# A change to a kernel

A Trainium2 kernel in raw Bass. Each change is traced through the code before it is run; then its result is given, and at the end why.

## The inputs

The reference program's inputs, by name, type and shape:

~~~text
L0_attn_x: float32 [4, 512, 128]
L0_attn_Wq: float32 [128, 128]
L0_attn_bq: float32 [128]
L0_attn_Wk: float32 [128, 128]
L0_attn_bk: float32 [128]
L0_attn_Wv: float32 [128, 128]
L0_attn_bv: float32 [128]
L0_attn_Wl: float32 [128, 128]
L0_attn_bl: float32 [128]
L0_attn_Wo: float32 [128, 128]
L0_attn_bo: float32 [128]
L0_ffn_W_r: float32 [128, 128]
L0_ffn_W_k: float32 [128, 128]
L0_ffn_W_v: float32 [128, 128]
L0_ffn_mu_r: float32 [128]
L0_ffn_mu_k: float32 [128]
~~~

## The kernel

This version passes the check below. Parts that the changes do not touch are left out, as marked.

~~~python
import concourse.bass as bass
from concourse import mybir
from contextlib import ExitStack
def sandwich_kernel(nc, x, Wq, bq, Wk, bk, Wv, bv, Wl, bl, Wo, bo, W_r, W_k, W_v, mu_r, mu_k, out):
    fp32 = mybir.dt.float32
    bf16 = mybir.dt.bfloat16
    u32 = mybir.dt.uint32
    ALU = mybir.AluOpType
    ACT = mybir.ActivationFunctionType
    AX = mybir.AxisListType
    ds = bass.ds
    NB, T, E = x.shape
    H = 16
    D = E // H
    P = 128
    NT = T // P
    GH = 4
    NG = H // GH
    BLK = NG * NT
    LEAD = 6
    PARTS = 3
    ROWS = PARTS * PARTS * D
    KEXP = ROWS + PARTS
    PAD = 64
    QUAD = 32
    SCALE = float(D) ** -0.5
# ... lines 27 to 29 left out
    with ctx:
        def sb(name, shape, dt=fp32):
            return ctx.enter_context(nc.sbuf_tensor(name, shape, dt))
        def pb(name, shape, dt=fp32):
            return ctx.enter_context(nc.psum_tensor(name, shape, dt))
        def sem(name):
            return ctx.enter_context(nc.semaphore(name))
        q_scr = nc.dram_tensor("q_scr", [NB, PARTS, D, H, T], bf16, kind="Internal").ap()
        k_scr = nc.dram_tensor("k_scr", [NB, D, PARTS, H, T], bf16, kind="Internal").ap()
# ... lines 39 to 42 left out
        w_T = sb("w_T", [P, 5, E])
        T_WK, T_WV, T_WR, T_WKF, T_WVF = range(5)
# ... lines 45 to 54 left out
        one = sb("one", [P, 1])
# ... lines 56 to 58 left out
        warm = sb("warm", [P, T], bf16)
# ... lines 60 to 65 left out
        xhT = sb("xhT", [P, 2, T])
        qf = sb("qf", [P, T])
        qr = sb("qr", [P, T])
        qp = sb("qp", [P, 2, PARTS, T], bf16)
        kf = sb("kf", [P, T])
        kr = sb("kr", [P, T])
        kp = sb("kp", [P, 2, PARTS, T], bf16)
        v_st = sb("v_st", [P, NB, NT * H * D])
        QS = [sb(f"QS{g}", [P, GH, T], bf16) for g in range(NG)]
        KS = [sb(f"KS{g}", [P, GH, T], bf16) for g in range(NG)]
        Vg = sb("Vg", [P, NG, NT, GH, QUAD])
        mx = sb("mx", [P, 2, GH * NT])
        mr = sb("mr", [P, 2, GH * NT])
        MC = GH * NT
        mm = sb("mm", [P, P], bf16)
        mmT = sb("mmT", [PARTS * MC, P], bf16)
        pT = sb("pT", [P, 2, GH, T])
        o_sb = sb("o_sb", [P, T])
        rsum = sb("rsum", [P, NT, GH])
        oq = sb("oq", [P, NT, H, D])
        oT = sb("oT", [P, T])
# ... lines 87 to 99 left out
        nm_1 = sb("nm_1", [P, NT])
        nb_1 = sb("nb_1", [P, NT])
        x1h = sb("x1h", [P, NT, E])
        xs = sb("xs", [P, 1 + T])
        dx = sb("dx", [P, T])
        xr = sb("xr", [P, T])
        xk = sb("xk", [P, T])
# ... lines 107 to 113 stand in the diff
        ve_f = sb("ve_f", [P, NT])
        rs_f = sb("rs_f", [P, NT])
        nm_f = sb("nm_f", [P, NT])
        nb_f = sb("nb_f", [P, NT])
        zf = sb("zf", [P, NT, E])
        out_sb = sb("out_sb", [P, NT, E])
# ... lines 120 to 123 left out
        psA = pb("psA", [P, 2, 2, T])
        psB = pb("psB", [P, 2, T])
        psO = pb("psO", [P, T])
        psM = pb("psM", [P, T])
        psM_b = psM[:, :].bitcast(bf16)
# ... lines 129 to 136 left out
        s_wtc = sem("s_wtc")
# ... lines 138 to 159 left out
        k_tak = sem("k_tak")
        k_r1 = sem("k_r1")
        k_p1 = sem("k_p1")
        k_p2 = sem("k_p2")
        v_rdy = sem("v_rdy")
        v_tak = sem("v_tak")
# ... lines 166 to 171 stand in the diff
        a_max = sem("a_max")
        m_p0 = sem("m_p0")
        m_r1 = sem("m_r1")
        m_p1 = sem("m_p1")
        m_p2 = sem("m_p2")
        m_rdy = sem("m_rdy")
# ... lines 178 to 204 left out
        x1T_tak = sem("x1T_tak")
        d_rdy = sem("d_rdy")
        xk_rdy = sem("xk_rdy")
        xr_rdy = sem("xr_rdy")
        kf_rdy = sem("kf_rdy")
        kf_tak = sem("kf_tak")
# ... lines 211 to 218 stand in the diff
        f_ve = sem("f_ve")
        f_rs = sem("f_rs")
        f_nm = sem("f_nm")
        f_nb = sem("f_nb")
        f_z = sem("f_z")
        out_rdy = sem("out_rdy")
# ... lines 225 to 239 left out
        z_1st = sem("z_1st")
        z_1ve = sem("z_1ve")
        z_1rs = sem("z_1rs")
        z_1h = sem("z_1h")
        z_xT = sem("z_xT")
        z_xs = sem("z_xs")
# ... lines 246 to 255 stand in the diff
        z_fve = sem("z_fve")
        z_frs = sem("z_frs")
        z_fc = sem("z_fc")
        z_out = sem("z_out")
        z_wr = sem("z_wr")
        z_bank = {"on": (psA[:, 0, 0, :], psA[:, 0, 1, :]), "oT": (psA[:, 1, 0, :], psA[:, 1, 1, :]),
                  "y": (psB[:, 0, :], psB[:, 1, :]), "x1T": (psM[:, :], psO[:, :])}
        z_bank.update({"r": z_bank["on"], "kf": z_bank["oT"], "f": z_bank["y"]})
        def z_cols(u):
            return slice(HALF * P * u, HALF * P * (u + 1))
        def z_tiles(u):
            return range(HALF * u, HALF * (u + 1))
        JOBS = [("F", "on-1", on_tak, NG, 0), ("M", "m1", m_tak, NG, 2), ("F", "oT", oT_tak, 1, 0),
                ("F", "y", y_tak, 1, 0), ("N", "on0", on_tak, NG, 1), ("M", "m2", m_tak, NG, 3),
                ("F", "x1T", x1T_tak, 1, 0), ("N", "on1", on_tak, NG, 2), ("M", "m3", m_tak, NG, 4),
                ("F", "r", r_tak, 1, 0), ("F", "kf", kf_tak, 1, 0), ("F", "f", f_tak, 1, 0),
                ("L", "m4", m_tak, NG, 5), ("N", "on2", on_tak, NG, 3)]
        PE_AT = {"on-1": (2, 1), "m1": (2, 4), "oT": (3, 0), "y": (3, 3), "on0": (5, 1), "m2": (6, 2),
                 "x1T": (8, 4), "on1": (9, 1), "m3": (10, 3), "r": (10, 4), "kf": (11, 3),
                 "f": (13, 0), "m4": (14, 3), "on2": (15, 0)}
        ACT_AT = {"o-1": (1, 1), "m1": (3, 0), "oT": (3, 1), "o0": (5, 0), "m2": (7, 0), "x1T": (9, 0),
                  "o1": (9, 0), "m3": (10, 1), "r": (11, 0), "kf": (12, 0), "o2": (13, 0),
# ... lines 278 to 284 stand in the diff
            have = [j for j in JOBS if not (first and j[0] == "F") and not (last and j[0] == "L")]
            at = [j[1] for j in have].index(job)
            if not at:
                return (m_tak, 1) if first else (on_tak, b * NG - 1)
            _, _, taken, a, c = have[at - 1]
            return taken, b * a + c
# ... lines 291 to 293 left out
        def score_bank(n, i, last):
            if last and n >= TAIL and i >= 2:
                return psA[:, 0, i - 2, :]
# ... lines 297 to 299 left out
        def _(sp):
            def load_x(b):
                sp.dma_start(x_all[:, b, :].rearrange("p (t c) -> p t c", t=NT),
                             x[b, :, :].rearrange("(t p) c -> p t c", p=P)).then_inc(s_xin[b], 16)
            load_x(0)
            for i, w in ((WK, Wk), (WV, Wv), (WL, Wl), (WQ, Wq)):
                sp.dma_start(w_in[:, i, :], w[:, :]).then_inc(s_w[i], 16)
            load_x(1)
            for i, v in ((V_BQ, bq), (V_BK, bk), (V_BV, bv), (V_BL, bl), (V_MR, mu_r), (V_MK, mu_k)):
                sp.dma_start(vec[:, i:i + 1], v.rearrange("(p a) -> p a", a=1)).then_inc(s_vec, 16)
            sp.dma_start(bo_row[:, :], bo.rearrange("(a n) -> a n", a=1)).then_inc(s_vec, 16)
            def write_part(b, i, scr, parts, made, written):
                sp.wait_ge(made, 2 * b + 2 if i == 0 else b + 1)
                sp.dma_start(scr.rearrange("d h n -> h d n"), parts[:, b % 2, i, :])\
                    .then_inc(written[b], 16)
            def write_q(b, i):
                write_part(b, i, q_scr[b, i, :, :, :], qp, (q_tak, q_p1, q_p2)[i], q_wr)
            def write_k(b, i):
                write_part(b, i, k_scr[b, :, i, :, :], kp, (k_tak, k_p1, k_p2)[i], k_wr)
            def write_parts(b):
# ... lines 320 to 325 stand in the diff
                             src.rearrange("a i d h n -> (a i d) (h n)").unsqueeze(1)
                             .broadcast_to([PARTS * D, PARTS, GH * T])).then_inc(ld[g], 16)
            def load_k(b, g):
                src = k_scr[ds(b, 1), :, :, GH * g:GH * (g + 1), :]
                for i in range(PARTS):
                    r = PARTS * D * i
                    sp.dma_start(KS[g][r:r + PARTS * D, :, :].rearrange("p h n -> p (h n)"),
                                 src.rearrange("a d j h n -> (a d j) (h n)")).then_inc(ld[g], 16)
            def put_maxima(n, g):
                sp.wait_ge(m_tak, n + 1)
                sp.dma_start(QS[g][ROWS:KEXP, :, :].rearrange("p h n -> p (h n)"),
                             mmT[:, :]).then_inc(m_in, 16)
            def store(b):
                sp.wait_ge(out_rdy, b + 1)
                sp.dma_start(out[ds(b, 1), :, :].rearrange("a (t p) c -> (a p) t c", p=P),
                             out_sb[:, :, :]).then_inc(out_wr, 16)
            for b in range(2, NB):
                load_x(b)
            for i in range(PARTS):
                write_k(0, i)
# ... lines 346 to 354 stand in the diff
            load_q(0, 1)
            for i in range(1, PARTS):
                write_q(1, i)
                write_k(1, i)
            for g in range(2, NG):
                load_k(0, g)
                load_q(0, g)
# ... lines 362 to 364 left out
            for b in range(1, NB):
                sp.wait_ge(q_wr[b], 16 * PARTS)
                sp.wait_ge(k_wr[b], 16 * PARTS)
            def batch(b, first, last):
                for g in range(NG):
                    if g < NG - 1 or not last:
                        put_maxima(b * NG + (g + 1), (g + 1) % NG)
                    if not last:
                        sp.wait_ge(b_rdy, b * (BLK * GH) + GH * NT * (g + 1))
                        load_q(b + 1, g)
                        load_k(b + 1, g)
# ... lines 376 to 378 left out
            with sp.Fori(1, NB - 1) as i:
                batch(i, False, False)
            batch(NB - 1, False, True)
            for u in range(2):
                sp.wait_ge(z_out, u + 1)
                sp.dma_start(out[NB - 1, z_cols(u), :].rearrange("(t p) c -> p t c", p=P),
                             out_sb[:, HALF * u:HALF * (u + 1), :]).then_inc(z_wr, 16)
            sp.wait_ge(out_wr, 16 * (NB - 1))
            sp.wait_ge(z_wr, 16 * 2)
        @block.gpsimd
        def _(pool):
# ... lines 390 to 398 left out
            for dst, value in ((neghalf, -0.5), (eps, EPS), (one, 1.0), (minus, -1.0)):
                last = nc.gpsimd.memset(dst[:, :], value)
            link(last)
            def copy(dst, src, free):
                return nc.gpsimd.tensor_tensor(dst, src, one[:, :].broadcast_to([P, free]), ALU.mult)
            def rstd_x(b):
                pool.wait_ge(x_st, (b + 1) * (2 * NT))
                nc.gpsimd.tensor_tensor(ve_x[:, b, :], mv_x[:, b, :, 1], eps[:, :],
                                        ALU.add).then_inc(x_ve, 1)
                pool.wait_ge(x_ve, b + 1)
                nc.gpsimd.tensor_tensor(rs_x[:, b, :], ve_x[:, b, :], neghalf[:, :],
                                        ALU.pow).then_inc(x_rs, 1)
            def scale_and_shift(b, stats, mv, ve, rs, nm, nb, v_sem, r_sem, m_sem, b_sem):
                pool.wait_ge(stats, (b + 1) * (2 * NT))
                nc.gpsimd.tensor_tensor(ve[:, :], mv[:, :, 1], eps[:, :], ALU.add).then_inc(v_sem, 1)
                nc.gpsimd.tensor_tensor(nm[:, :], mv[:, :, 0], minus[:, :], ALU.mult).then_inc(m_sem, 1)
# ... lines 415 to 418 left out
                nc.gpsimd.tensor_tensor(nb[:, :], nm[:, :], rs[:, :], ALU.mult).then_inc(b_sem, 1)
# ... lines 420 to 430 left out
            def v_group(b, g, first):
# ... lines 432 to 434 left out
                nc.gpsimd.tensor_tensor(Vg[:, g, :, :, 0:D], v[:, :, GH * g:GH * (g + 1), :],
                                        one[:, :].unsqueeze(2).unsqueeze(3).broadcast_to([P, NT, GH, D]),
                                        ALU.mult).then_inc(vg_rdy, 1)
            def split_maxima(n, g):
# ... lines 439 to 442 left out
                copy(mm[:, 0:MC], m, MC).then_inc(m_p0, 1)
# ... lines 444 to 446 left out
                copy(mm[:, MC:2 * MC], r, MC).then_inc(m_p1, 1)
# ... lines 448 to 450 left out
            def pad(g):
                nc.gpsimd.memset(KS[g][PAD:KEXP, :, :].rearrange("p h n -> p (h n)").bitcast(u32),
# ... lines 453 to 455 left out
            rstd_x(0)
            pool.wait_ge(x_rs, 1)
            for g in range(NG):
                pad(g)
            link(nc.gpsimd.memset(ones_row[:, :], 1.0))
            rstd_x(1)
            pool.wait_ge(x_rs, 2)
            link(nc.gpsimd.memset(mm[:, :], 0.0))
# ... lines 464 to 471 stand in the diff
            split_qk(2)
            split_maxima(0, 0)
            split_qk(3)
            def batch(b, first, last):
                if not first:
                    v_group(b, NG - 1, False)
# ... lines 478 to 486 left out
                if not first:
                    scale_and_shift(b - 1, x1_st, mv_1, ve_1, rs_1, nm_1, nb_1, x1_ve, x1_rs, x1_nm,
                                    x1_nb)
                    normalise_rows(b - 1, x1, x1h, rs_1, nb_1, x1_nb, x1_h, None)
                    subtract_previous(b - 1)
                if not last:
# ... lines 493 to 499 stand in the diff
                    split_maxima(b * NG + 4, 0)
                if not first:
                    finish(b - 1)
            def normalise_rows(e, src, dst, rs, nb, shifts, done, before):
                pool.wait_ge(shifts, e + 1)
                if before is not None and later(e):
                    pool.wait_ge(before, e)
                nc.gpsimd.tensor_tensor(idle_p[:, :], one[:, :], one[:, :], ALU.mult)
                for t in range(NT):
                    last = nc.gpsimd.tensor_scalar(dst[:, t, :], src[:, t, :], rs[:, t:t + 1],
                                                   nb[:, t:t + 1], ALU.mult, ALU.add)
                last.then_inc(done, 1)
            def add_x(e):
                pool.wait_ge(y_z, e + 1)
                nc.gpsimd.tensor_tensor(x1[:, :, :].rearrange("p t c -> p (t c)"),
                                        x_all[:, ds(e, 1), :].rearrange("p a n -> p (a n)"),
                                        zy[:, :, :].rearrange("p t c -> p (t c)"),
                                        ALU.add).then_inc(x1_rdy, 1)
            def subtract_previous(e):
# ... lines 519 to 528 stand in the diff
                                        ALU.mult).then_inc(ka_rdy, 1)
            def finish(e):
                scale_and_shift(e, f_st, mv_f, ve_f, rs_f, nm_f, nb_f, f_ve, f_rs, f_nm, f_nb)
                normalise_rows(e, f_sb, zf, rs_f, nb_f, f_nb, f_z, out_rdy)
                pool.wait_ge(f_z, e + 1)
                if later(e):
                    pool.wait_ge(out_wr, e * 16)
                nc.gpsimd.tensor_tensor(out_sb[:, :, :], x1[:, :, :], zf[:, :, :],
                                        ALU.add).then_inc(out_rdy, 1)
# ... lines 538 to 541 left out
            def z_rstd(u, stats, mv, ve, rs, v_sem, r_sem):
                h = slice(HALF * u, HALF * (u + 1))
                pool.wait_ge(stats, 2 * HALF * (u + 1))
                nc.gpsimd.tensor_tensor(ve[:, h], mv[:, h, 1], eps[:, h], ALU.add).then_inc(v_sem, 1)
# ... lines 546 to 551 left out
            for u in range(2):
                pool.wait_ge(z_relu, u + 1)
                nc.gpsimd.tensor_tensor(kact[:, z_cols(u)], krelu[:, z_cols(u)], krelu[:, z_cols(u)],
                                        ALU.mult).then_inc(z_ka, 1)
# ... lines 556 to 558 left out
        def _(act):
# ... lines 560 to 562 left out
            nc.scalar.copy(w_T[:, 0:2, :].rearrange("p a n -> p (a n)"), psA[:, 0, 0, 0:2 * E])\
                .then_inc(s_wtc, 1)
            def scale_x(t):
                act.wait_ge(x_c, t // 2 + 1)
                act.wait_ge(x_rs, 1)
                nc.scalar.activation(xh[:, 0, t, :], xh[:, 0, t, :], ACT.Identity,
                                     scale=rs_x[:, 0, t:t + 1]).then_inc(x_ha, 1)
# ... lines 570 to 572 left out
            nc.scalar.copy(w_kl[:, :, :].rearrange("p a n -> p (a n)"), psA[:, 1, 0, 0:2 * E])\
                .then_inc(s_wklc, 1)
            def take_xT(b):
# ... lines 576 to 578 left out
                nc.scalar.copy(xhT[:, b % 2, :], psB[:, 0, :]).then_inc(xT_tak, 1)
            def take_parts(b, ps, full, parts, bias, ready, r1, taken, written):
# ... lines 581 to 583 left out
                if b >= 2:
                    act.wait_ge(written[b - 2], 16 * PARTS)
                nc.scalar.activation(full[:, :], ps[:, :], ACT.Identity, bias=bias).then_inc(taken, 1)
                nc.scalar.activation(parts[:, b % 2, 0, :], ps[:, :], ACT.Identity,
                                     bias=bias).then_inc(taken, 1)
            def take_q(b):
                take_parts(b, psO, qf, qp, vec[:, V_BQ:V_BQ + 1], q_rdy, q_r1, q_tak, q_wr)
            def take_k(b):
                take_parts(b, psM, kf, kp, b_kl[:, 0:1], k_rdy, k_r1, k_tak, k_wr)
            def second_part(b, rest, parts, r1, p1):
                act.wait_ge(r1, b + 1)
                nc.scalar.copy(parts[:, b % 2, 1, :], rest[:, :]).then_inc(p1, 1)
            def take_v(b):
                act.wait_ge(v_rdy, b + 1)
                nc.scalar.copy(v_st[:, b, :], psB[:, 1, :]).then_inc(v_tak, 1)
            def take_first_part(ps, parts, bias, ready, taken):
                act.wait_ge(ready, 1)
                nc.scalar.activation(parts[:, 0, 0, :], ps[:, :], ACT.Identity,
                                     bias=bias).then_inc(taken, 2)
            take_xT(0)
            act.wait_ge(s_bklc, 2)
            take_first_part(psM, kp, b_kl[:, 0:1], k_rdy, k_tak)
            take_first_part(psO, qp, vec[:, V_BQ:V_BQ + 1], q_rdy, q_tak)
            second_part(0, kr, kp, k_r1, k_p1)
            second_part(0, qr, qp, q_r1, q_p1)
            take_v(0)
# ... lines 610 to 616 stand in the diff
                    act.wait_ge(m_in, n * 16)
                nc.scalar.copy(mmT[:, :], bank[0:PARTS * MC, 0:P]).then_inc(m_tak, 1)
            take_xT(1)
            act.wait_ge(s_bo, 1)
            for t in range(NT):
                last = nc.scalar.copy(bout[:, t, :], psA[:, 1, 1, 0:E])
            last.then_inc(s_boc, 1)
            def take_first_maxima(_):
                take_maxima(0, psB[:, 0, :].bitcast(bf16))
            def second_q(b):
                second_part(b, qr, qp, q_r1, q_p1)
            def second_k(b):
# ... lines 629 to 636 stand in the diff
                if later(n):
                    act.wait_ge(on_rdy, n)
                nc.scalar.copy(o_sb[:, :], psO[:, :]).then_inc(o_tak, 1)
            def take_oT(e):
                act.wait_ge(oT_rdy, e + 1)
                nc.scalar.copy(oT[:, :], psM[:, :]).then_inc(oT_tak, 1)
            def take_x1T(e):
                act.wait_ge(x1T_rdy, e + 1)
                nc.scalar.copy(xs[:, 1:1 + T], psM[:, :]).then_inc(x1T_tak, 1)
            def take_kf(e):
                act.wait_ge(kf_rdy, e + 1)
# ... lines 648 to 654 stand in the diff
                    act.wait_ge(pv_done, b * BLK + (n - 1))
                nc.scalar.activation(pT[:, n % 2, i, :], score_bank(n, i, last), ACT.Exp,
                                     scale=SCALE).then_inc(e_rdy, 1)
            def batch(b, first, last):
                for n in range(BLK):
                    take_results(b, n, 0, first, last)
# ... lines 661 to 665 left out
            def take_results(b, n, half, first, last):
                here = [name for name in ACT_AT if ACT_AT[name] == (n, half)]
                for g in range(-1, NG - 1):
                    if f"o{g}" in here and not (g < 0 and first):
                        take_o(b * NG + g)
                for g in range(1, NG + 1):
                    if f"m{g}" in here and not (g == NG and last):
# ... lines 673 to 675 left out
                if "oT" in here:
                    take_oT(b - 1)
                if "x1T" in here:
                    take_x1T(b - 1)
                if "r" in here:
                    take_r(b - 1)
                if "kf" in here:
# ... lines 683 to 687 left out
            for u in range(2):
                act.wait_ge(z_oT, u + 1)
                nc.scalar.copy(oT[:, z_cols(u)], z_bank["oT"][u][:, z_cols(u)]).then_inc(z_oTc, 1)
            def z_take_x1T(u):
                act.wait_ge(z_xT, u + 1)
                nc.scalar.copy(xs[:, 1 + HALF * P * u:1 + HALF * P * (u + 1)],
# ... lines 694 to 705 stand in the diff
                                     ACT.Relu).then_inc(z_relu, 1)
# ... lines 707 to 716 stand in the diff
                for t in z_tiles(u):
                    last = nc.scalar.activation(zf[:, t, :], f_sb[:, t, :], ACT.Identity, scale=-1.0,
                                                bias=mv_f[:, t, 0:1])
                last.then_inc(z_fc, 1)
        @block.vector
        def _(dve):
# ... lines 723 to 734 left out
            def x_normalise(b):
                dve.wait_ge(x_rs, b + 1)
                for t in range(NT):
                    last = nc.vector.tensor_scalar(xh[:, b, t, :], x_all[:, b, E * t:E * (t + 1)],
                                                   mv_x[:, b, t, 0:1], rs_x[:, b, t:t + 1],
                                                   ALU.subtract, ALU.mult)
                last.then_inc(x_h, 1)
            def first_rest(ps, bias, rest, parts, taken, r1):
                dve.wait_ge(taken, 2)
                nc.vector.scalar_tensor_tensor(out=rest[:, :], in0=ps[:, :], scalar=bias,
                                               in1=parts[:, 0, 0, :], op0=ALU.add,
# ... lines 746 to 757 left out
            for t in (0, 2):
                nc.vector.tensor_scalar(xh[:, 0, t, :], x_all[:, 0, E * t:E * (t + 1)],
                                        mv_x[:, 0, t, 0:1], rs_x[:, 0, t:t + 1],
                                        ALU.subtract, ALU.mult).then_inc(x_h0, 1)
# ... lines 762 to 764 left out
            nc.vector.tensor_tensor(b_kl[:, 0:1], psA[:, 1, 1, 0:1], vec[:, V_BL:V_BL + 1],
                                    ALU.add).then_inc(s_bklc, 1)
            nc.vector.tensor_tensor(b_kl[:, 1:2], psA[:, 1, 1, 1:2], vec[:, V_BL:V_BL + 1],
                                    ALU.add).then_inc(s_bklc, 1)
            dve.wait_ge(s_bklc, 2)
            first_rest(psM, b_kl[:, 0:1], kr, kp, k_tak, k_r1)
            first_rest(psO, vec[:, V_BQ:V_BQ + 1], qr, qp, q_tak, q_r1)
            third_part(kr, kp, k_p1, k_p2)
            third_part(qr, qp, q_p1, q_p2)
            x_normalise(1)
            nc.vector.tensor_copy(bvl_wide[:, :], b_kl[:, 1:2].broadcast_to([P, P])).then_inc(s_wide, 1)
# ... lines 776 to 781 stand in the diff
                    dve.wait_ge(m_p2, group - 1)
                c = NT * h + 2 * u
                nc.vector.tensor_reduce(out=mx[:, g % 2, c:c + 2], in_=psA[:, u, :, :],
                                        axis=AX.X, op=ALU.max).then_inc(a_max, 1)
            def normalise(n, g, oq_read):
                dve.wait_ge(on_rdy, n + 1)
                o = psM[:, :].rearrange("p (t h c) -> p t h c", t=NT, h=GH)
                nc.vector.reciprocal(rsum[:, :, :], o[:, :, :, D]).then_inc(o_rec, 1)
                dve.wait_ge(o_rec, n + 1)
                if oq_read is not None:
                    dve.wait_ge(oT_rdy, oq_read)
                nc.vector.tensor_tensor(oq[:, :, GH * g:GH * (g + 1), :], o[:, :, :, 0:D],
                                        rsum[:, :, :].unsqueeze(3).broadcast_to([P, NT, GH, D]),
                                        ALU.mult).then_inc(on_tak, 1)
# ... lines 796 to 803 stand in the diff
                                        bout[:, :, :].rearrange("p t c -> p (t c)"),
                                        ALU.add).then_inc(y_tak, 1)
                dve.wait_ge(y_tak, e + 1)
            def y_stats(e, first):
                src, to = (lambda t: ysb[:, t, :]), (y_st, e)
                if first:
# ... lines 810 to 816 left out
                    tile_stats(src, st_1, to, range(HALF))
                else:
                    stats(src, st_1, mv_1, to, range(HALF, NT))
            def mix(e, dst, mu, s):
                dve.wait_ge(d_rdy, e + 1)
                nc.vector.scalar_tensor_tensor(out=dst[:, :], in0=dx[:, :], scalar=vec[:, mu:mu + 1],
# ... lines 823 to 831 stand in the diff
                if first:
# ... lines 833 to 842 stand in the diff
                    g, h = ahead // GH % NG, ahead % GH
                    for u in range(2):
                        if ahead < BLK or not last:
                            maxima(b * NG + ahead // GH, b * BLK + ahead, g, h, u,
                                   u == 0 and (ahead >= 2 * GH or not first))
                        after_maxima(b, n, u, first)
                    if last and n == BLK - LEAD:
                        last_weights()
            def last_weights():
                for i, (mu, w) in enumerate(((V_MR, T_WR), (V_MK, T_WKF))):
                    nc.vector.tensor_scalar(w_mix[:, 2 * i, :], w_T[:, w, :], vec[:, mu:mu + 1], None,
                                            ALU.mult).then_inc(z_w, 1)
                nc.vector.tensor_scalar(w_mix[:, 4, :], w_T[:, T_WVF, :], -1.0, None,
                                        ALU.mult).then_inc(z_w, 1)
# ... lines 857 to 860 left out
                for i, w in enumerate((T_WR, T_WKF)):
                    nc.vector.tensor_tensor(w_mix[:, 2 * i + 1, :], w_T[:, w, :], w_mix[:, 2 * i, :],
# ... lines 863 to 870 left out
            def after_maxima(b, n, u, first):
                here = [name for name in DVE_AT if DVE_AT[name] == (n, u)]
                for g in range(-1, NG - 1):
                    if f"on{g}" in here and not (g < 0 and first):
# ... lines 875 to 878 left out
                if "y" in here:
                    take_y(e)
                for half in range(2):
                    if f"y_stats{half}" in here:
                        y_stats(e, half == 0)
                    if f"x1_stats{half}" in here:
                        x1_stats(e, half == 0)
                if "xr" in here:
# ... lines 887 to 895 stand in the diff
                    if f"f_stats{half}" in here:
                        f_stats(e, half == 0)
            batch(0, True, False)
            with dve.Fori(1, NB - 1) as i:
                batch(i, False, False)
            batch(NB - 1, False, True)
            e = NB - 1
            def z_normalise(u):
                dve.wait_ge(z_on, u + 1)
                h = slice(HALF * u, HALF * (u + 1))
                o = z_bank["on"][u][:, z_cols(u)].rearrange("p (t h c) -> p t h c", t=HALF, h=GH)
                nc.vector.reciprocal(rsum[:, h, :], o[:, :, :, D]).then_inc(z_rec, 1)
                dve.wait_ge(z_rec, u + 1)
                nc.vector.tensor_tensor(oq[:, h, GH * (NG - 1):H, :], o[:, :, :, 0:D],
                                        rsum[:, h, :].unsqueeze(3).broadcast_to([P, HALF, GH, D]),
                                        ALU.mult).then_inc(z_oq, 1)
# ... lines 912 to 917 left out
            def z_y(u):
                return lambda t: z_bank["y"][u][:, E * t:E * (t + 1)]
            def z_take_y(u):
                dve.wait_ge(z_yp, u + 1)
                z_stats(u, z_y(u), st_y, mv_y, z_yst)
            def z_scale_add(u, src, rs, other, dst, scales, done):
                dve.wait_ge(scales, u + 1)
                for t in z_tiles(u):
                    last = nc.vector.scalar_tensor_tensor(out=dst[:, t, :], in0=src(t),
                                                          scalar=rs[:, t:t + 1], in1=other(t),
                                                          op0=ALU.mult, op1=ALU.add)
                last.then_inc(done, 1)
            def z_take_x1(u):
# ... lines 931 to 933 left out
            def z_write(u):
                dve.wait_ge(z_fc, u + 1)
                z_scale_add(u, lambda t: zf[:, t, :], rs_f, lambda t: x1[:, t, :], out_sb, z_frs, z_out)
            def z_normalise_x1(u):
                dve.wait_ge(z_1rs, u + 1)
                for t in z_tiles(u):
# ... lines 940 to 955 stand in the diff
            for u in range(2):
# ... lines 957 to 963 stand in the diff
            z_take_f(1)
            dve.wait_ge(out_wr, 16 * (NB - 1))
            z_write(0)
            z_write(1)
        @block.tensor
        def _(pe):
            def keep_warm(count, bank=psA[:, 1, 0, :]):
# ... lines 971 to 975 left out
            for j, i in ((T_WK, WK), (T_WV, WV), (T_WR, WR), (T_WKF, WKF), (T_WVF, WVF)):
                pe.wait_ge(s_w[i], 16)
                bank, c = (0, j) if j < 2 else (1, j - 2)
                nc.tensor.transpose(psA[:, 0, bank, E * c:E * (c + 1)], w_in[:, i, :],
                                    ident[:, :]).then_inc(s_wt, 1)
            def product_by_tile(lhs, rhs, ready):
                for t in range(NT):
                    last = nc.tensor.matmul(psM[:, E * t:E * (t + 1)], lhs[:, P * t:P * (t + 1)], rhs,
                                            start=True, stop=True)
                last.then_inc(ready, 1)
            def transposes(src, ready):
                for t in range(NT):
                    last = nc.tensor.transpose(psM[:, P * t:P * (t + 1)], src(t), ident[:, :])
# ... lines 989 to 1005 left out
            def job_k(e):
# ... lines 1007 to 1011 left out
                nc.tensor.matmul(psM[:, :], w_kl[:, 0, :], xhT[:, e % 2, :], start=True, stop=True)\
# ... lines 1013 to 1035 left out
            def job_kf(e):
                pe.wait_ge(xk_rdy, e + 1)
                nc.tensor.matmul(psM[:, :], w_T[:, T_WKF, :], xk[:, :], start=True, stop=True)\
                    .then_inc(kf_rdy, 1)
            def job_r(e):
                pe.wait_ge(xr_rdy, e + 1)
                product_by_tile(xr, w_T[:, T_WR, :], r_rdy)
# ... lines 1043 to 1050 stand in the diff
                t = 2 * u + j
                score = nc.tensor.matmul(psA[:, u, j, :], QS[g][0:ROWS, h, P * t:P * (t + 1)],
                                         KS[g][0:ROWS, h, :], start=True, stop=True)
                if j == 1:
                    score.then_inc(a_rdy, 1)
            def scores_for_exponentials(b, n, i, later_tile, last):
                g, t = n // NT, n % NT
                if t == 0 and i == 0:
# ... lines 1059 to 1062 left out
                elif last and (n > TAIL or n == TAIL and i >= 2):
                    pe.wait_ge(e_rdy, b * (BLK * GH) + (n * GH + i - 3))
                elif later_tile:
                    pe.wait_ge(e_rdy, b * (BLK * GH) + (n * GH + i - 1))
                nc.tensor.matmul(score_bank(n, i, last), KS[g][0:KEXP, i, P * t:P * (t + 1)],
                                 QS[g][0:KEXP, i, :], start=True, stop=True).then_inc(b_rdy, 1)
            def times_v(b, n, later_group):
# ... lines 1070 to 1074 left out
                pe.wait_ge(e_rdy, b * (BLK * GH) + GH * (n + 1))
                for i in range(GH):
# ... lines 1077 to 1079 left out
            pe.wait_ge(s_wtc, 1)
            pe.wait_ge(s_w[WL], 16)
            for j in range(2):
                nc.tensor.matmul(psA[:, 1, 0, E * j:E * (j + 1)], w_T[:, T_WK + j, :], w_in[:, WL, :],
# ... lines 1084 to 1087 left out
            for j in range(2):
                nc.tensor.matmul(psA[:, 1, 1, j:j + 1], w_in[:, WL, :], vec[:, V_BK + j:V_BK + j + 1],
# ... lines 1090 to 1100 left out
            nc.tensor.matmul(psA[:, 1, 1, 0:E], bvl_wide[:, :], w_in[:, WO, :], start=True, stop=False)
            nc.tensor.matmul(psA[:, 1, 1, 0:E], ones_row[:, :], bo_row[:, :], start=False,
                             stop=True).then_inc(s_bo, 1)
            job_q(1)
            job_k(1)
            job_v(1)
            keep_warm(4)
            pe.wait_ge(s_wtc, 3)
            LEAD_JOBS = {(0, 0): (("xT", 2),),
                         (1, 0): (("q", 2),),
# ... lines 1111 to 1117 stand in the diff
                    if a == 0 and u == 1:
                        pe.wait_ge(s_boc, 1)
                    if a == GH and u == 1:
# ... lines 1121 to 1127 stand in the diff
            pe.wait_ge(m_tak, 1)
            def batch(b, first, last):
                def jobs(n, place):
                    for kind, name, _, _, _ in JOBS:
                        if PE_AT[name] == (n, place) and not (first and kind == "F") \
                                and not (last and kind == "L"):
                            pe.wait_ge(*job_before(b, name, first, last))
                            run_job(name)
                def run_job(name):
                    if name.startswith("on"):
                        job_on(b * NG + int(name[2:]))
                    elif name.startswith("m"):
# ... lines 1140 to 1143 left out
                for n in range(BLK):
                    ahead = n + LEAD
                    def for_maxima(u, j):
                        if ahead < BLK or not last:
                            scores_for_maxima(b + ahead // BLK, b * BLK + ahead, ahead // GH % NG,
                                              ahead % GH, u, j)
# ... lines 1150 to 1180 left out
            def z_transposes(u, bank, src, ready):
                for t in z_tiles(u):
                    last = nc.tensor.transpose(z_bank[bank][u][:, P * t:P * (t + 1)], src(t), ident[:, :])
                last.then_inc(ready, 1)
            def z_product_by_tile(u, bank, *terms, ready):
                for t in z_tiles(u):
                    for i, (lhs, rhs) in enumerate(terms):
                        last = nc.tensor.matmul(z_bank[bank][u][:, E * t:E * (t + 1)], lhs(t), rhs,
# ... lines 1189 to 1194 left out
            def z_bias_y(u):
                nc.tensor.matmul(z_bank["y"][u][:, z_cols(u)], ones_row[:, :],
                                 w_cen[0:1, 1, :].unsqueeze(1).broadcast_to([1, HALF, E]),
                                 start=True, stop=False)
            def z_product_y(u):
                for t in z_tiles(u):
                    last = nc.tensor.matmul(z_bank["y"][u][:, E * t:E * (t + 1)],
# ... lines 1202 to 1219 left out
            def z_product_k(u):
                for i in range(2):
                    c = HALF * P * u + (1 - i)
                    last = nc.tensor.matmul(z_bank["kf"][u][:, z_cols(u)], w_mix[:, 2 + i, :],
# ... lines 1224 to 1255 left out
~~~

## The check

Each version is built for the chip and then run in the instruction-level simulator with its race detector on. The run must end, and the outputs must be finite and agree with the reference within bounds. A version can fail by a data race, a semaphore race, a deadlock, NaN or inf, wrong values, a read of memory that it has not written, or a refusal by the build. The simulator fills memory that was never written with NaN and refuses most reads of bytes that still belong to an earlier tile. The race detector takes semaphore waits and drains, with what follows from them, as order. Queue order serves between TensorE's matmuls and transposes, except in the row-tile case below; on another engine it does not order a compute instruction's write after an earlier compute instruction's read, whatever the distance. It also counts as data races, when nothing orders them, two engines on one PSUM bank and 32-partition quadrant, reads included; two matmuls from different row tiles of one tiling mode into one bank and quadrant; and two Pool instructions in which different Q7 cores both read or both write the same 16 partitions, the cores being counted from each operand's start partition. A wait on an engine's compute instruction covers its earlier compute instructions. Most reads of SBUF or PSUM bytes last written under another tensor's name are refused, padding included.

## Change 1, to the kernel above

~~~diff
--- before.py
+++ after.py
@@ -107,7 +107,6 @@
         krelu = sb("krelu", [P, T])
         kact = sb("kact", [P, T])
         er = sb("er", [P, NT * E])
-        rr = sb("rr", [P, NT * E])
         f_sb = sb("f_sb", [P, NT, E])
         st_f = sb("st_f", [P, NT, 6])
         mv_f = sb("mv_f", [P, NT, 2])
@@ -166,6 +165,7 @@
         q_wr = [sem(f"q_wr{b}") for b in range(NB)]
         k_wr = [sem(f"k_wr{b}") for b in range(NB)]
         ld = [sem(f"ld{g}") for g in range(NG)]
+        ld_first = sem("ld_first")
         LW = 1 + PARTS
         vg_rdy = sem("vg_rdy")
         a_rdy = sem("a_rdy")
@@ -211,8 +211,6 @@
         ka_rdy = sem("ka_rdy")
         r_rdy = sem("r_rdy")
         r_tak = sem("r_tak")
-        r_add = sem("r_add")
-        r_rec = sem("r_rec")
         f_rdy = sem("f_rdy")
         f_tak = sem("f_tak")
         f_st = sem("f_st")
@@ -246,10 +244,8 @@
         z_r = sem("z_r")
         z_kf = sem("z_kf")
         z_er = sem("z_er")
-        z_add = sem("z_add")
         z_relu = sem("z_relu")
         z_ka = sem("z_ka")
-        z_gate = sem("z_gate")
         z_fp = sem("z_fp")
         z_f = sem("z_f")
         z_fst = sem("z_fst")
@@ -278,7 +274,7 @@
                   "m4": (15, 0)}
         DVE_AT = {"on-1": (2, 0), "y": (3, 1), "y_stats0": (3, 1), "y_stats1": (3, 1), "on0": (5, 1),
                   "x1_stats0": (6, 1), "x1_stats1": (6, 1), "xr": (9, 1), "on1": (9, 1), "xk": (10, 1),
-                  "gate0": (11, 0), "gate1": (11, 0), "gate2": (11, 1), "gate3": (12, 1), "f": (13, 1),
+                  "f": (13, 1),
                   "f_stats0": (13, 1), "on2": (15, 0), "f_stats1": (15, 1)}
         JOBS.sort(key=lambda j: PE_AT[j[1]])
         def job_before(b, job, first, last):
@@ -320,6 +316,18 @@
                 for i in range(PARTS):
                     write_q(b, i)
                     write_k(b, i)
+            def load_heads(b, g, h, loaded):
+                for i in range(PARTS):
+                    r = PARTS * D * i
+                    sp.dma_start(KS[g][r:r + PARTS * D, h:h + 2, :].rearrange("p h n -> p (h n)"),
+                                 k_scr[b, :, :, GH * g + h:GH * g + h + 2, :]
+                                 .rearrange("d j h n -> (d j) (h n)")).then_inc(loaded, 16)
+                if h == 0:
+                    sp.wait_ge(q_wr[b], 16 * PARTS)
+                sp.dma_start(QS[g][0:ROWS, h:h + 2, :].rearrange("p h n -> p (h n)"),
+                             q_scr[b, :, :, GH * g + h:GH * g + h + 2, :]
+                             .rearrange("i d h n -> (i d) (h n)").unsqueeze(1)
+                             .broadcast_to([PARTS * D, PARTS, 2 * T])).then_inc(loaded, 16)
             def load_q(b, g):
                 src = q_scr[ds(b, 1), :, :, GH * g:GH * (g + 1), :]
                 sp.dma_start(QS[g][0:ROWS, :, :].rearrange("p h n -> p (h n)"),
@@ -346,9 +354,8 @@
                 write_q(0, i)
             sp.wait_ge(s_pad, NG)
             sp.wait_ge(k_wr[0], 16 * PARTS)
-            load_k(0, 0)
-            sp.wait_ge(q_wr[0], 16 * PARTS)
-            load_q(0, 0)
+            load_heads(0, 0, 0, ld_first)
+            load_heads(0, 0, 2, ld[0])
             write_q(1, 0)
             write_k(1, 0)
             load_k(0, 1)
@@ -464,8 +471,8 @@
             link(nc.gpsimd.memset(Vg[:, :, :, :, D:D + 1], 1.0))
             link(nc.gpsimd.memset(xs[:, 0:1], 0.0))
             rstd_x(2)
+            rstd_x(3)
             split_qk(1)
-            rstd_x(3)
             pool.wait_ge(v_tak, 1)
             for g in range(NG):
                 v_group(0, g, True)
@@ -493,7 +500,6 @@
                     v_group(b + 1, 1, False)
                 split_maxima(b * NG + 3, 3)
                 if not first:
-                    add_one(b - 1)
                     square(b - 1)
                 if not last:
                     v_group(b + 1, 2, False)
@@ -519,10 +525,6 @@
                 pool.wait_ge(x1T_tak, e + 1)
                 nc.gpsimd.tensor_tensor(dx[:, :], xs[:, 1:1 + T], xs[:, 0:T],
                                         ALU.subtract).then_inc(d_rdy, 1)
-            def add_one(e):
-                pool.wait_ge(r_tak, e + 1)
-                nc.gpsimd.tensor_tensor(rr[:, :], er[:, :], one[:, :].broadcast_to([P, NT * E]),
-                                        ALU.add).then_inc(r_add, 1)
             def square(e):
                 pool.wait_ge(kf_tak, e + 1)
                 nc.gpsimd.tensor_tensor(kact[:, :], krelu[:, :], krelu[:, :],
@@ -610,7 +612,8 @@
             act.wait_ge(s_wt, 5)
             nc.scalar.copy(w_T[:, 2:4, :].rearrange("p a n -> p (a n)"), psA[:, 0, 1, 0:2 * E])\
                 .then_inc(s_wtc, 1)
-            nc.scalar.copy(w_T[:, 4, :], psA[:, 0, 1, 2 * E:3 * E]).then_inc(s_wtc, 1)
+            nc.scalar.activation(w_T[:, T_WVF, :], psA[:, 0, 1, 2 * E:3 * E], ACT.Identity,
+                                 scale=0.5).then_inc(s_wtc, 1)
             def take_maxima(n, bank=psM_b):
                 act.wait_ge(m_rdy, n + 1)
                 if later(n):
@@ -629,8 +632,8 @@
                 second_part(b, kr, kp, k_r1, k_p1)
             for take, b in ((take_q, 1), (take_k, 1), (take_v, 1), (second_q, 1), (take_xT, 2),
                             (second_k, 1), (take_q, 2), (take_k, 2), (take_v, 2), (second_q, 2),
-                            (take_xT, 3), (second_k, 2), (take_first_maxima, 0), (take_q, 3),
-                            (take_k, 3), (take_v, 3), (second_q, 3), (second_k, 3)):
+                            (take_xT, 3), (second_k, 2), (take_q, 3), (take_k, 3),
+                            (take_first_maxima, 0), (take_v, 3), (second_q, 3), (second_k, 3)):
                 take(b)
             def take_o(n):
                 act.wait_ge(pv_done, (n + 1) * NT)
@@ -648,7 +651,7 @@
                 nc.scalar.activation(krelu[:, :], psM[:, :], ACT.Relu).then_inc(kf_tak, 1)
             def take_r(e):
                 act.wait_ge(r_rdy, e + 1)
-                nc.scalar.activation(er[:, :], psM[:, :], ACT.Exp, scale=-1.0).then_inc(r_tak, 1)
+                nc.scalar.activation(er[:, :], psM[:, :], ACT.Tanh, scale=0.5).then_inc(r_tak, 1)
             def exponentials(b, n, i, last):
                 act.wait_ge(b_rdy, b * (BLK * GH) + (n * GH + i + 1))
                 if n >= 2 or later(b):
@@ -694,12 +697,8 @@
                                z_bank["x1T"][u][:, z_cols(u)]).then_inc(z_xs, 1)
             def z_take_r(u):
                 act.wait_ge(z_r, u + 1)
-                nc.scalar.activation(er[:, z_cols(u)], z_bank["r"][u][:, z_cols(u)], ACT.Exp,
-                                     scale=-1.0).then_inc(z_er, 1)
-            def z_add_one(u):
-                act.wait_ge(z_er, u + 1)
-                nc.scalar.activation(rr[:, z_cols(u)], er[:, z_cols(u)], ACT.Identity,
-                                     bias=one[:, :]).then_inc(z_add, 1)
+                nc.scalar.activation(er[:, z_cols(u)], z_bank["r"][u][:, z_cols(u)], ACT.Tanh,
+                                     scale=0.5).then_inc(z_er, 1)
             def z_take_k(u):
                 act.wait_ge(z_kf, u + 1)
                 nc.scalar.activation(krelu[:, z_cols(u)], z_bank["kf"][u][:, z_cols(u)],
@@ -707,10 +706,8 @@
             z_take_x1T(0)
             z_take_r(0)
             z_take_x1T(1)
-            z_add_one(0)
             z_take_k(0)
             z_take_r(1)
-            z_add_one(1)
             z_take_k(1)
             for u in range(2):
                 act.wait_ge(z_fst, 2 * HALF * (u + 1))
@@ -776,6 +773,7 @@
             x_stats(2)
             x_stats(3)
             x_normalise(2)
+            x_normalise(3)
             def maxima(group, a, g, h, u, free):
                 dve.wait_ge(a_rdy, a * 2 + (u + 1))
                 if h == 0 and u == 0 and free:
@@ -796,8 +794,6 @@
             for a in range(LEAD):
                 for u in range(2):
                     maxima(a // GH, a, a // GH, a % GH, u, False)
-                if a == 1:
-                    x_normalise(3)
             def take_y(e):
                 dve.wait_ge(y_rdy, e + 1)
                 nc.vector.tensor_tensor(ysb[:, :, :].rearrange("p t c -> p (t c)"), psM[:, :],
@@ -823,9 +819,10 @@
                                                in1=xs[:, 0:T], op0=ALU.mult, op1=ALU.add).then_inc(s, 1)
             def take_f(e):
                 dve.wait_ge(f_rdy, e + 1)
-                dve.wait_ge(r_rec, (e + 1) * NT)
-                nc.vector.tensor_tensor(f_sb[:, :, :].rearrange("p t c -> p (t c)"), psM[:, :],
-                                        er[:, :], ALU.mult).then_inc(f_tak, 1)
+                dve.wait_ge(r_tak, e + 1)
+                nc.vector.scalar_tensor_tensor(out=f_sb[:, :, :].rearrange("p t c -> p (t c)"),
+                                               in0=er[:, :], scalar=one[:, :], in1=psM[:, :],
+                                               op0=ALU.add, op1=ALU.mult).then_inc(f_tak, 1)
                 dve.wait_ge(f_tak, e + 1)
             def f_stats(e, first):
                 src, to = (lambda t: f_sb[:, t, :]), (f_st, e)
@@ -833,10 +830,6 @@
                     tile_stats(src, st_f, to, range(HALF))
                 else:
                     stats(src, st_f, mv_f, to, range(HALF, NT))
-            def sigmoid_part(e, t):
-                dve.wait_ge(r_add, e + 1)
-                nc.vector.reciprocal(er[:, E * t:E * (t + 1)], rr[:, E * t:E * (t + 1)])\
-                    .then_inc(r_rec, 1)
             def batch(b, first, last):
                 for n in range(BLK):
                     ahead = n + LEAD
@@ -887,9 +880,6 @@
                     mix(e, xr, V_MR, xr_rdy)
                 if "xk" in here:
                     mix(e, xk, V_MK, xk_rdy)
-                for t in range(NT):
-                    if f"gate{t}" in here:
-                        sigmoid_part(e, t)
                 if "f" in here:
                     take_f(e)
                 for half in range(2):
@@ -940,16 +930,14 @@
                     last = nc.vector.tensor_scalar(x1h[:, t, :], x1[:, t, :], mv_1[:, t, 0:1],
                                                    rs_1[:, t:t + 1], ALU.subtract, ALU.mult)
                 last.then_inc(z_1h, 1)
-            def z_take_gate(u):
-                dve.wait_ge(z_add, u + 1)
-                nc.vector.reciprocal(er[:, z_cols(u)], rr[:, z_cols(u)]).then_inc(z_gate, 1)
             def z_take_f(u):
                 dve.wait_ge(z_fp, u + 1)
-                dve.wait_ge(z_gate, u + 1)
+                dve.wait_ge(z_er, u + 1)
                 h = slice(HALF * u, HALF * (u + 1))
-                nc.vector.tensor_tensor(f_sb[:, h, :].rearrange("p t c -> p (t c)"),
-                                        z_bank["f"][u][:, z_cols(u)], er[:, z_cols(u)],
-                                        ALU.mult).then_inc(z_f, 1)
+                nc.vector.scalar_tensor_tensor(out=f_sb[:, h, :].rearrange("p t c -> p (t c)"),
+                                               in0=er[:, z_cols(u)], scalar=one[:, :],
+                                               in1=z_bank["f"][u][:, z_cols(u)],
+                                               op0=ALU.add, op1=ALU.mult).then_inc(z_f, 1)
                 dve.wait_ge(z_f, u + 1)
                 z_stats(u, lambda t: f_sb[:, t, :], st_f, mv_f, z_fst)
             dve.wait_ge(pv_done, NB * BLK)
@@ -957,7 +945,7 @@
                 nc.vector.tensor_copy(o_sb[:, z_cols(u)], psO[:, z_cols(u)]).then_inc(z_o, 1)
             z_normalise(0)
             z_normalise(1)
-            for step in (z_take_y, z_take_x1, z_normalise_x1, z_take_gate):
+            for step in (z_take_y, z_take_x1, z_normalise_x1):
                 step(0)
                 step(1)
             z_take_f(0)
@@ -1043,8 +1031,10 @@
             def job_f(e):
                 pe.wait_ge(ka_rdy, e + 1)
                 product_by_tile(kact, w_T[:, T_WVF, :], f_rdy)
-            def scores_for_maxima(e, a, g, h, u, j, free=False):
-                if u == 0 and j == 0 and h == 0:
+            def scores_for_maxima(e, a, g, h, u, j, free=False, halves=False):
+                if u == 0 and j == 0 and h == 0 and halves:
+                    pe.wait_ge(ld_first, 16 * LW)
+                elif u == 0 and j == 0 and h == (2 if halves else 0):
                     pe.wait_ge(ld[g], (e + 1) * (16 * LW))
                 if j == 0 and not free:
                     pe.wait_ge(a_max, a * 2 + (u - 1))
@@ -1111,7 +1101,8 @@
                          (1, 1): (("k", 2),),
                          (2, 0): (("v", 2),),
                          (2, 1): (("xT", 3),),
-                         (4, 0): (("q", 3), ("k", 3),),
+                         (3, 0): (("q", 3),),
+                         (3, 1): (("k", 3),),
                          (5, 0): (("v", 3),)}
             for a in range(LEAD):
                 for u in range(2):
@@ -1121,7 +1112,7 @@
                         pe.wait_ge(xT_tak, NB)
                         job_m(0, psB[:, 0, :].bitcast(bf16))
                     for j in range(2):
-                        scores_for_maxima(0, a, a // GH, a % GH, u, j, a == 0)
+                        scores_for_maxima(0, a, a // GH, a % GH, u, j, a == 0, a < GH)
                     for job, e in LEAD_JOBS.get((a, u), ()):
                         {"xT": job_xT, "q": job_q, "k": job_k, "v": job_v}[job](e)
             pe.wait_ge(v_tak, NB)
~~~

### Trace

1. The diff, in order.
- `rr` goes; `ld_first` is added; `r_add`, `r_rec`, `z_add`, `z_gate` go; the four `gate` entries leave `DVE_AT`.
- SP: `load_heads` loads QS[0] and KS[0] two heads at a time, on `ld_first` and then `ld[0]`.
- Pool: `rstd_x(3)` moves before `split_qk(1)`; `add_one` goes.
- ACT: w_T slot 4 is copied with scale 0.5; `take_q`/`take_k` of 3 move ahead of `take_first_maxima`; Exp becomes Tanh with scale 0.5 into `er`; `z_add_one` goes.
- DVE: `x_normalise(3)` moves before the lead maxima; `take_f` and `z_take_f` become `scalar_tensor_tensor`; the reciprocals go.
- PE: `scores_for_maxima` gains `halves`; `job_q(3)` and `job_k(3)` move to (3,0) and (3,1).

2. Arithmetic of the gate. sigmoid(r) = 0.5·(1 + tanh(r/2)). `er` = tanh(r/2), and the DVE forms (er + 1)·psM. The factor 0.5 sits in `w_T[:, T_WVF, :]`, with T_WVF = 4, the slot that the old copy wrote. Its printed users are `job_f` and `w_mix[:, 4, :]`, which is -1.0 times the same slot. Does the sign survive in the tail? The tail's f is negated, zf = -f + mean(f), and that is multiplied by rs and added to x1, so the sign cancels and 0.5 is present once on both paths. Values match the old formula.

3. Legality. in0 = `er` in SBUF, in1 in PSUM, scalar `one[:, :]` a [P, 1] fp32 pointer in SBUF. The Trainium skill's PSUM page permits at most one PSUM tensor input per VectorE instruction, and there is one. All operands start at partition 0. `one` is written by the Pool memset under its own name; the DVE waits `x_rs` in `x_normalise` long before, and a wait on a Pool instruction covers the earlier memset. The ScalarE page lists tanh inside `exp_and_others`, and the back end inserts table loads, so the Exp/Tanh mixture is sound.

4. Removed waits in the loop. `take_f` lost `r_rec` and gained `dve.wait_ge(r_tak, e + 1)`, which is the producer of `er`. Can `take_r(e+1)` overwrite `er` while `take_f(e)` reads? The job after "f" in a middle batch is m4: `job_before` gives (f_tak, b), and PE waits it before any later `job_r`. ACT waits `r_rdy`, so the write follows the read. In the last batch m4 is dropped by the "L" filter; the next job is on2, and it too gets (f_tak, b), before the tail's `z_r`.

5. Did `r_add`, Pool to DVE, carry another order? `take_f` writes `f_sb`, which Pool's `finish(e-1)` reads. PE's `job_f` waits `ka_rdy` from `square(e)`, issued on Pool after `finish(e-1)`; the DVE waits `f_rdy`. That chain remains. Pool's lost wait on `r_tak` is subsumed: `square` waits `kf_tak`, and kf at ACT slot (12,0) follows r at (11,0). PE's release of psM before kf is (r_tak, b), still incremented by the Tanh.

6. Tail. `z_take_f(u)` waits `z_fp` and `z_er` ≥ u+1; `z_take_r(u)` increments `z_er` by one for each half, in order 0, 1. The columns read are `z_cols(u)`, those written. The f bank is psB[:, u, :]. `z_ka` comes from Pool after its last `finish`; the PE product waiting on it lies in omitted lines, not altered by the diff. No printed reader of `rr`, `z_add` or `z_gate` remains.

7. Split loads. D = 8, so PARTS·D = 24 and ROWS = 72. In `k_scr[0, :, :, h:h+2, :]`, d steps 3·H·T and j steps H·T, so (d j) merges into 24 rows, and (h n) is 2T contiguous. In `q_scr`, i steps D·H·T and d steps H·T, so (i d) merges; with the broadcast it gives 24·3·2T elements, as the 72 × 2T destination. K copies go to rows 0-23, 24-47 and 48-71, after `s_pad` and `k_wr[0]` ≥ 48. The h == 0 call waits `q_wr[0]` ≥ 48 before the first Q read, and the h == 2 call follows that wait on SP.

8. Counts. Each call issues four DMAs: `ld_first` ends at 64 and `ld[0]` at 64, with LW = 4. PE at a = 0 (h = 0) waits `ld_first` ≥ 64; a = 1 uses head 1; a = 2 (h = 2) waits `ld[0]` ≥ 64; a = 4 has halves false and h = 0, so waits `ld[1]` ≥ 64. Batch 1 adds `load_q` 16 plus `load_k` 48, giving 128 = 2·64. Could the later DMAs fill the first count? They wait on `b_rdy` ≥ 16, which PE raises only after its own `ld[0]` wait. The semaphore is not shared ambiguously. Heads 2 and 3 land in other columns than PE reads for heads 0 and 1.

9. `rstd_x(3)` and `x_normalise(3)`. Pool waits `x_st` ≥ 32, met after `x_stats(3)`; the DVE issues `x_stats(2)`, `x_stats(3)` before `x_normalise(2)` and `x_normalise(3)`, so no loop forms. `x_rs` reaches 4 without Pool needing ACT's batch 1 results. Slots of `ve_x`, `rs_x`, `xh` are indexed by b, so nothing is overwritten. `xT` of 3 at (2,1) gets its rows earlier than before.

10. Is there a cycle in the lead? PE at (3,0) runs `job_q(3)`, needing `take_xT(3)`, which ACT does after `second_q(2)`; that needs Pool's `split_qk(2)`, which is ahead of `split_maxima(0, 0)` and needs takes of jobs (1,0) and (1,1). These all precede (3,0). ACT next does `second_k(2)`, `take_q(3)`, `take_k(3)`; their jobs sit at (3,0) and (3,1), before `job_m(0, ...)` at (4,1). `take_q(3)` also needs `q_wr[1]` ≥ 48: SP writes it after `load_heads` from `second_q(1)` and `split_qk(1)`, independent of the maxima. Pool then reaches `split_maxima(0, 0)`, whose maxima a = 0..3 PE has issued. ACT's `take_first_maxima` follows, then `take_v(3)` for (5,0). New PE and ACT orders agree: q3, k3, m, v3.

11. Banks. `job_q(3)` and `job_k(3)` use psO and psM; take_q/take_k read them on ACT. Later PE use follows `pe.wait_ge(v_tak, NB)`, and `take_v(3)` is after both on ACT. The interior waits of `job_q` and `job_k` are omitted and unchanged. psB bank 0 for maxima still waits `xT_tak` ≥ NB.

12. Weighing. No fault was found. The riskiest new access is PE's read of heads 2 and 3 of QS[0] and KS[0], closed by `elif u == 0 and j == 0 and h == (2 if halves else 0)` with `ld[0]` ≥ 64; next is the lead reordering, whose PE and ACT orders agree. The forecast is that the check passes.

Verdict before the run: it passes the check (chance of passing: 88 in 100).

### Result

The version passed the check. It also gave the right result on a Trainium2 chip.

## Why change 1 passed

A near version failed with a semaphore race:

~~~text
SemaphoreRace: PE (I-2399) waits for semaphore $155 ld0 >= 64, which can be met by SP (I-81) (incremented it to 16), SP (I-82) (incremented it to 32), SP (I-83) (incremented it to 48), SP (I-85) (incremented it to 64) and also by SP (I-86) (incremented it to 80), SP (I-87) (incremented it to 96), SP (I-88) (incremented it to 112), SP (I-89) (incremented it to 128): on hardware the wait may pass after either.
~~~

From that version to this one:

~~~diff
--- before.py
+++ after.py
@@ -166,4 +166,5 @@
         k_wr = [sem(f"k_wr{b}") for b in range(NB)]
         ld = [sem(f"ld{g}") for g in range(NG)]
+        ld_first = sem("ld_first")
         LW = 1 + PARTS
         vg_rdy = sem("vg_rdy")
@@ -316,10 +317,10 @@
                     write_q(b, i)
                     write_k(b, i)
-            def load_heads(b, g, h):
+            def load_heads(b, g, h, loaded):
                 for i in range(PARTS):
                     r = PARTS * D * i
                     sp.dma_start(KS[g][r:r + PARTS * D, h:h + 2, :].rearrange("p h n -> p (h n)"),
                                  k_scr[b, :, :, GH * g + h:GH * g + h + 2, :]
-                                 .rearrange("d j h n -> (d j) (h n)")).then_inc(ld[g], 16)
+                                 .rearrange("d j h n -> (d j) (h n)")).then_inc(loaded, 16)
                 if h == 0:
                     sp.wait_ge(q_wr[b], 16 * PARTS)
@@ -327,5 +328,5 @@
                              q_scr[b, :, :, GH * g + h:GH * g + h + 2, :]
                              .rearrange("i d h n -> (i d) (h n)").unsqueeze(1)
-                             .broadcast_to([PARTS * D, PARTS, 2 * T])).then_inc(ld[g], 16)
+                             .broadcast_to([PARTS * D, PARTS, 2 * T])).then_inc(loaded, 16)
             def load_q(b, g):
                 src = q_scr[ds(b, 1), :, :, GH * g:GH * (g + 1), :]
@@ -354,6 +355,6 @@
             sp.wait_ge(s_pad, NG)
             sp.wait_ge(k_wr[0], 16 * PARTS)
-            load_heads(0, 0, 0)
-            load_heads(0, 0, 2)
+            load_heads(0, 0, 0, ld_first)
+            load_heads(0, 0, 2, ld[0])
             write_q(1, 0)
             write_k(1, 0)
@@ -1032,8 +1033,8 @@
                 product_by_tile(kact, w_T[:, T_WVF, :], f_rdy)
             def scores_for_maxima(e, a, g, h, u, j, free=False, halves=False):
-                if u == 0 and j == 0 and h == 0:
-                    pe.wait_ge(ld[g], e * (16 * LW) + 16 * LW * (2 if g == 0 and not halves else 1))
-                if halves and u == 0 and j == 0 and h == 2:
-                    pe.wait_ge(ld[0], 16 * LW * 2)
+                if u == 0 and j == 0 and h == 0 and halves:
+                    pe.wait_ge(ld_first, 16 * LW)
+                elif u == 0 and j == 0 and h == (2 if halves else 0):
+                    pe.wait_ge(ld[g], (e + 1) * (16 * LW))
                 if j == 0 and not free:
                     pe.wait_ge(a_max, a * 2 + (u - 1))
~~~

The easiest place to break is the split load of `KS[0]` and `QS[0]`. SP issues four DMAs for heads 0 and 1, then four more for heads 2 and 3, and no wait on PE stands between the two calls.

In the near version all eight raise `ld[0]`, so PE's wait for 64 can be filled by either call. The message names these instructions: I-81, I-82, I-83 and I-85 take the count from 0 to 64, while I-86 to I-89 take it on to 128. The DMA page of the Trainium skill gives the rule: an intermediate value does not say which bytes have landed, and each in-flight slot should have its own semaphore. Heads 0 and 1 might still be partly unlanded when PE passes.

This version gives the first call its own count: `load_heads(0, 0, 0, ld_first)`. PE waits `pe.wait_ge(ld_first, 16 * LW)`, 64, at a = 0. At a = 2 it waits `ld[0]` for 64, which is the whole total of the second call.

The next increments of `ld[0]` come from batch 1's loads, behind SP's wait on `b_rdy`. PE raises `b_rdy` only after the lead, so those loads cannot fill the earlier wait. `a < GH` keeps later groups on the ordinary wait.

The trace in hindsight. The forecast was right. Step 8 decided it: `ld_first` ends at 64, `ld[0]` at 64 and then 128, and the later loads stand behind `b_rdy` ≥ 16. Recounted, these hold. Steps 10 and 11 rest partly on left-out lines, among them the bodies of `split_qk`, `job_q` and `job_k`; the result settles, for the runs made, that the new lead order does not hang and raises no reported race. Step 2's doubt about the sign is settled by the agreeing outputs.

To carry over. When one load is split into parts that a consumer waits for separately, check that each intermediate wait's count can be reached only by the DMAs it names: a separate semaphore for each part in flight does this, a shared running count does so only where the later DMAs' increments are ordered after the wait, or after the increments that the wait counts.
